# A change to a kernel

A Trainium2 kernel in raw Bass. Each change is traced through the code before it is run; then its result is given, and at the end why.

## The inputs

The reference program's inputs, by name, type and shape:

~~~text
x: float32 [16, 64, 128]
ctx_1024: float32 [16, 64, 128]
_lenS2: int32 [16]
mask_BxSxS2_ik0: int32 [16, 64, 64]
L0_xattn_wq: float32 [128, 128]
L0_xattn_bq: float32 [128]
L0_xattn_wk: float32 [128, 128]
L0_xattn_bk: float32 [128]
L0_xattn_wv: float32 [128, 128]
L0_xattn_bv: float32 [128]
L0_xattn_wo: float32 [128, 128]
L0_xattn_bo: float32 [128]
L0_ffn_router_w: float32 [4, 128, 4]
L0_ffn_router_b: float32 [4, 4]
L0_ffn_ln_g: float32 [4, 4, 128]
L0_ffn_ln_b: float32 [4, 4, 128]
L0_ffn_w1: float32 [4, 4, 128, 512]
L0_ffn_b1: float32 [4, 4, 512]
L0_ffn_w2: float32 [4, 4, 512, 128]
L0_ffn_b2: float32 [4, 4, 128]
L1_xattn_Wq: float32 [128, 128]
L1_xattn_bq: float32 [128]
L1_xattn_Wk: float32 [128, 128]
L1_xattn_bk: float32 [128]
L1_xattn_Wv: float32 [128, 128]
L1_xattn_bv: float32 [128]
L1_xattn_Wo: float32 [128, 128]
L1_xattn_bo: float32 [128]
L1_ffn_gate_w: float32 [128, 8]
L1_ffn_gate_b: float32 [8]
L1_ffn_w1: float32 [8, 128, 512]
L1_ffn_b1: float32 [8, 512]
L1_ffn_w2: float32 [8, 512, 128]
L1_ffn_b2: float32 [8, 128]
L2_xattn_wq: float32 [16, 8, 8]
L2_xattn_bq: float32 [16, 8]
L2_xattn_wk: float32 [16, 8, 8]
L2_xattn_bk: float32 [16, 8]
L2_xattn_wv: float32 [16, 8, 8]
L2_xattn_bv: float32 [16, 8]
L2_xattn_wo: float32 [128, 128]
L2_xattn_bo: float32 [128]
L2_ffn_Wr: float32 [128, 8]
L2_ffn_br: float32 [8]
L2_ffn_W1: float32 [8, 128, 512]
L2_ffn_b1: float32 [8, 512]
L2_ffn_W2: float32 [8, 512, 128]
L2_ffn_b2: float32 [8, 128]
L3_xattn_wq: float32 [128, 128]
L3_xattn_wk: float32 [128, 128]
L3_xattn_wv: float32 [128, 128]
L3_xattn_wo: float32 [128, 128]
L3_xattn_bo: float32 [128]
L3_ffn_Wq: float32 [128, 128]
L3_ffn_Wk: float32 [128, 128]
L3_ffn_Wv: float32 [128, 128]
L3_ffn_Wo: float32 [128, 128]
L3_ffn_g1: float32 [128]
L3_ffn_b1: float32 [128]
L3_ffn_g2: float32 [128]
L3_ffn_b2: float32 [128]
L3_ffn_Wg: float32 [128, 8]
L3_ffn_W1: float32 [8, 128, 64]
L3_ffn_W2: float32 [8, 64, 128]
~~~

## The kernel

This version passes the check below. Parts that the changes do not touch are left out, as marked.

~~~python
from contextlib import ExitStack
import concourse.bass as bass
from concourse import mybir
F32 = mybir.dt.float32
I32 = mybir.dt.int32
F32R = mybir.dt.float32r
ALU = mybir.AluOpType
ACT = mybir.ActivationFunctionType
AX = mybir.AxisListType.X
P = 128
BATCH, SEQ = 16, 64
TILES = BATCH * SEQ // P
HEADS, HD = 16, 8
FF = 512
CH = FF // P
EPS = 1e-5
SCALE = HD ** -0.5
NEG_MASK = -1e9 / SCALE
NEG_CACHE = -1e30 / SCALE
CAPACITY = int(1.25 * BATCH * SEQ / 8)
LAYERS0, E0, E8 = 4, 4, 8
CACHE, SELF = 3, 4
SCORES_FIRST = CACHE
GROUPS = [2, 2, 2, 4, 2]
GROUP_BASE = [TILES * sum(GROUPS[:a]) for a in range(5)]
B1_L0, LNG_L0, LNB_L0, B1_L1 = 0, 64, 80, 96
B1_L2, BQ, BK, BV = 128, 160, 166, 172
UNITS = 2 * LAYERS0
HALF = TILES // 2
# ... lines 30 to 34 left out
def build(nc, A, out):
    with ExitStack() as ctx:
        def sb(name, shape, dt=F32):
            return ctx.enter_context(nc.sbuf_tensor(name, shape, dt))
        def sem(name):
            return ctx.enter_context(nc.semaphore(name))
# ... lines 41 to 46 left out
        w1r = [[sb(f"w1r{i}_{n}", [P, FF], F32R) for n in ("hi", "lo")] for i in range(E0)]
        hs = [sb(f"hs{i}", [P, CH, 512]) for i in range(2)]
        w1s = [sb(f"w1s{i}", [P, FF]) for i in range(E0)]
# ... lines 50 to 125 left out
        ps = ctx.enter_context(nc.psum_tensor("ps", [P, 8, 512], F32))
# ... lines 127 to 135 left out
        S = {n: sem(n) for n in names}
        block = ctx.enter_context(nc.Block())
        def shape(a):
            return (4, 4, P) if a == CACHE else (2, 8, SEQ)
        def sview(a, par):
            n, j, k = shape(a)
            b0 = 0 if a == CACHE else 2 * par
            return ps[:, b0:b0 + n, :].rearrange("p i (j k) -> p i j k", k=k)
        tile_values = bankA[:, 2 * P:4 * P]
        def pview(a, par):
            n, j, k = shape(a)
            return prob[par][:, 0:HEADS * k].rearrange("p (i j k) -> p i j k", i=n, k=k)
        def kview(a, par):
            k = shape(a)[2]
            return kbd[par][:, 0:HEADS * k].rearrange("p (s j k) -> p s j k", s=2, k=k)
        def attention_tiles(a, eng, body, extra=None):
            def at(t):
                ok = [t + d if 0 <= t + d < TILES else None for d in (2, 1, 0, -1, 3)]
                body(*ok, t % 2)
                if extra is not None:
                    extra(t)
            for t in range(-3, 1):
                at(t)
            with eng.Fori(0, 2) as pair:
                t = 2 * pair + 1
                body(t + 2, t + 1, t, t - 1, t + 3, 1)
                body(t + 3, t + 2, t + 1, t, t + 4, 0)
            for t in range(5, TILES + 1):
                at(t)
        def V(a, t):
            return TILES * a + t + 1
        def W(a, t, half=1):
            if a == CACHE:
                return TILES * a + 2 * t + half + 1
            return TILES * (a + (a > CACHE)) + t + 1
        def halves(a):
            return [(0, slice(0, 2)), (1, slice(2, 4))] if a == CACHE else [(1, slice(0, 2))]
        def wait(eng, name, value):
            if not isinstance(value, int) or value > 0:
                eng.wait_ge(S[name], value)
        @block.sync
        def _(sp):
            sp.dma_start(ctx_tok[:], A["ctx_1024"].rearrange("b s d -> (b s) d").rearrange("(t p) d -> p t d", p=P)).then_inc(S["in_ctx"], 16)
            for slot, n in enumerate(("wq", "wk", "wv", "wo")):
                sp.dma_start(nat[:, slot, :], A[f"L0_xattn_{n}"]).then_inc(S["in_w0"], 16)
            sp.wait_ge(S["c_rows"], 1)
            sp.dma_start(bt_rows[0:32, 1, :], A["L2_ffn_b1"].rearrange("e (c f) -> (e c) f", f=P)).then_inc(S["in_tab"], 16)
            sp.dma_start(x[:], A["x"].rearrange("b s d -> (b s) d").rearrange("(t p) d -> p t d", p=P)).then_inc(S["in_x"], 16)
            sp.dma_start(len_i[:], A["_lenS2"].partition_broadcast(P)).then_inc(S["in_len"], 16)
            small = [(rbias[:, 0:16], A["L0_ffn_router_b"].rearrange("l e -> (l e)").partition_broadcast(P)),
                     (rw[:, 0:16].rearrange("p (l e) -> p l e", e=E0), A["L0_ffn_router_w"].rearrange("l h e -> h l e")),
                     (b2_l0[:], A["L0_ffn_b2"].rearrange("l e h -> e l h")),
                     (rbias[:, 16:24], A["L1_ffn_gate_b"].partition_broadcast(P)),
                     (rbias[:, 24:32], A["L2_ffn_br"].partition_broadcast(P)),
                     (rw[:, 16:24], A["L1_ffn_gate_w"]), (rw[:, 24:32], A["L2_ffn_Wr"]), (rw[:, 32:40], A["L3_ffn_Wg"]),
                     (b2_l12[:, 0, :], A["L1_ffn_b2"]), (b2_l12[:, 1, :], A["L2_ffn_b2"])]
            small += [(bcast[:, n, :], A[f"L3_ffn_{v}"].partition_broadcast(P)) for n, v in enumerate(("g1", "b1", "g2", "b2"))]
            small += [(bt_rows[0:64, 0, :], A["L0_ffn_b1"].rearrange("l e (c f) -> (l e c) f", f=P)),
                      (bt_rows[64:80, 0, :], A["L0_ffn_ln_g"].rearrange("l e h -> (l e) h")),
                      (bt_rows[80:96, 0, :], A["L0_ffn_ln_b"].rearrange("l e h -> (l e) h")),
                      (bt_rows[96:128, 0, :], A["L1_ffn_b1"].rearrange("e (c f) -> (e c) f", f=P))]
            assert len(small) == SMALL_LOADS
# ... lines 198 to 208 left out
            def expert(w1, w2, e, i):
                sp.dma_start(w1s[i][:], w1[bass.ds(e, 1), :, :].rearrange("o h f -> (o h) f")).then_inc(S[f"in_w1_{i}"], 16)
                sp.dma_start(w2s[i][:], w2[bass.ds(e, 1), :, :, :].rearrange("o f c h -> (o f) c h")).then_inc(S[f"in_w2_{i}"], 16)
            w1_0, w2_0 = A["L0_ffn_w1"].rearrange("l e h f -> (l e) h f"), A["L0_ffn_w2"].rearrange("l e (c f) h -> (l e) f c h", f=P)
# ... lines 213 to 218 left out
            sp.dma_start(w1c[:], A["L3_ffn_W1"].rearrange("e h f -> h e f")).then_inc(S["in_w2nd"], 16)
            sp.dma_start(w2c[:], A["L3_ffn_W2"].rearrange("(c g) f h -> (g f) c h", c=CH)).then_inc(S["in_w2nd"], 16)
            for w1, w2, base in ((A["L1_ffn_w1"], A["L1_ffn_w2"].rearrange("e (c f) h -> e f c h", f=P), STEP_L1),
                                 (A["L2_ffn_W1"], A["L2_ffn_W2"].rearrange("e (c f) h -> e f c h", f=P), STEP_L2)):
# ... lines 223 to 232 left out
        def _(pool):
# ... lines 234 to 274 left out
            pool.wait_ge(S["c_dve"], 1)
            def mult(o, a, b):
                return pool.tensor_tensor(o, a, b, ALU.mult)
            def power(v, s, e, n, name, val):
                pool.wait_ge(S[name + "mv"], val)
                pool.tensor_tensor(e, v, epow[:, TILES:TILES + n], ALU.add).then_inc(S[name + "ve"], 1)
                pool.wait_ge(S[name + "ve"], val)
                pool.tensor_tensor(s, e, epow[:, 0:n], ALU.pow).then_inc(S[name + "rstd"], 1)
            def attention(a, extra):
                def body(f, s, c, p, nn, par):
                    if f is not None:
                        wait(pool, "a_s", W(a, f) - (4 if a == CACHE else 2))
                        if isinstance(f, int) and f == 0:
                            if a < CACHE:
# ... lines 289 to 305 left out
                    if f is not None and a >= CACHE:
                        pool.wait_ge(S["a_qk_sb"], V(a, f))
                        k0 = SEQ if a == CACHE else 0
                        mult(kv[:, :, :, k0:k0 + SEQ], kT[par][:, :, None, :].broadcast_to(full), hm).then_inc(S["a_kbd"], 1)
                    if c is not None and a < CACHE:
                        wait(pool, "a_o", V(a, c) - 2)
                        pool.nop(nofuse=True)
                        pool.tensor_copy(vbd[par][:], values_all[:, bass.ds(c * 2, 2), :, :]).then_inc(S["a_vb"], 1)
                    if c is not None and a == CACHE:
                        wait(pool, "a_o", V(a, c) - 2)
                        pool.nop(nofuse=True)
                        pool.tensor_copy(vca[par][0:SEQ, :, :, 0:HD],
                                         cacheV[:, bass.ds(c * 2, 2), :].rearrange("k b (h d) -> k b h d", d=HD)
                                         ).then_inc(S["a_vpast"], 1)
                attention_tiles(a, pool, body, extra)
            def norm(k, h):
                tiles = slice(HALF * h, HALF * h + HALF)
                power(mv8[:, tiles, 1], rstd8[:, tiles], ve8[:, tiles], HALF, "n_", k + 1)
            def at(steps):
                return lambda t: norm(*steps[t]) if t in steps else None
            attention(0, at({6: (NORM_A, 0), 8: (NORM_U0, 0)}))
            pool.wait_ge(S["in_wt"], 16 * WEIGHT_LOADS)
            for n in range(3):
                mult(nat[:, 4 + n, :].rearrange("p (h d) -> p h d", d=HD), rows8[:, n:n + 1, :].broadcast_to([P, HEADS, HD]),
                     m16[:, :, None].broadcast_to([P, HEADS, HD])).then_inc(S["c_bd"], 1)
            def split_weights(e, n, loads):
                pool.wait_ge(S[f"in_w1_{e}"], loads)
                pool.nop(nofuse=True)
                pool.tensor_scalar(w1r[e][0][:], w1s[e][:], 1.0, None, ALU.mult).then_inc(S["e_whi"], 1)
                pool.wait_ge(S["e_whi"], n + 1)
                pool.tensor_tensor(w1r[e][1][:], w1s[e][:], w1r[e][0][:], ALU.subtract).then_inc(S["e_w"], 1)
            def unit(l, h, last=False):
                v = 2 * l + h
                if h == 0:
                    if not isinstance(l, int) or l > 0:
                        pool.wait_ge(S["e_xe"], 2 * E0 * l)
                        pool.nop(nofuse=True)
                    gb = bt[:, LNG_L0:LNB_L0 + 16].rearrange("p (w l e) -> p w l e", w=2, e=E0)
                    pool.tensor_copy(lay_gb[:], gb[:, :, bass.ds(l, 1), :].rearrange("p w o e -> p w (o e)")
                                     ).then_inc(S["lay_pool"], 1)
                    pool.wait_ge(S["lay_pool"], l + 1)
                pool.wait_ge(S["n_T_sb"], 2 * v + 2)
                for e in range(E0):
                    if e == 2 and not last:
                        norm(v + 3, 1 - h)
                    if h == 0 and (e > 0 or isinstance(l, int) and l == 0):
                        wait(pool, "e_h", CH * (E0 * v + e - E0 + 1))
                        split_weights(e, E0 * l + e, 16 * (l + 1))
                    step = E0 * v + e
                    slot, parts = xe[e % 2], xr[e % 2]
                    wait(pool, "e_h", CH * (step - 1))
                    pool.nop(nofuse=True)
                    for dst in (slot, parts[0]):
                        pool.tensor_scalar(dst[:], xhT[:, 512 * h:512 * h + 512], lay_gb[:, 0, e:e + 1], lay_gb[:, 1, e:e + 1],
                                           ALU.mult, ALU.add).then_inc(S["e_xf"], 1)
                    pool.wait_ge(S["e_xf"], 2 * step + 2)
                    pool.tensor_tensor(parts[1][:], slot[:], parts[0][:], ALU.subtract).then_inc(S["e_xe"], 1)
                if h == 1 and not last:
                    pool.wait_ge(S["e_h"], CH * (E0 * v + 1))
                    split_weights(0, E0 * l + E0, 16 * (l + 2))
            norm(NORM_B, 1)
            def layer_weights(m, base):
                n = LAYERS0 * E0 + E8 * m
                for e in range(2):
                    split_weights(e, n + e, 16 * (LAYERS0 + E8 // 2 * m + 1))
                with pool.Fori(1, E8 // 2) as pair:
                    for i in range(2):
                        pool.wait_ge(S["e_h"], CH * (base + 4 * pair + 2 * i - 2))
                        split_weights(i, n + 2 * pair + i, 16 * (LAYERS0 + E8 // 2 * m + 1) + 16 * pair)
            pool.wait_ge(S["c_b_sb"], 2)
            for h in range(2):
                unit(0, h)
            with pool.Fori(1, LAYERS0 - 1) as l:
                for h in range(2):
                    unit(l, h)
            for h in range(2):
                unit(LAYERS0 - 1, h, last=(h == 1))
            attention(1, at({6: (NORM_L1, 0)}))
            norm(NORM_L1 + 1, 1)
            layer_weights(0, STEP_L1)
            attention(2, at({6: (NORM_L2, 0)}))
            norm(NORM_L2 + 1, 1)
            layer_weights(1, STEP_L2)
            pool.wait_ge(S["c_past"], 4)
            pool.wait_ge(S["k_sb"], 8)
            for s in range(2):
                mult(keys_all[:, s], keys_all[:, s], past_k[:].rearrange("p t k -> p (t k)")).then_inc(S["c_cache"], 1)
            pool.wait_ge(S["in_cv"], 16)
            mult(cacheV[:], cacheV[:], past_v[0:SEQ, :, None].broadcast_to([SEQ, BATCH, P])).then_inc(S["c_cache"], 1)
            pool.wait_ge(S["c_cache"], 3)
            attention(CACHE, at({6: (NORM_MID, 0)}))
# ... lines 397 to 401 left out
        def _(act):
            def copy(o, i):
                return act.activation(o, i, ACT.Copy)
            def ld(dst, src, s):
                act.dma_start(dst, src).then_inc(S[s], 16)
# ... lines 407 to 414 left out
            for g in range(2):
                act.wait_ge(S["c_cT"], g + 1)
                copy(ctxT[:, 512 * g:512 * g + 512], ps[:, 5 + g, :]).then_inc(S["c_c_sb"], 1)
            def weights(g):
                act.wait_ge(S["c_wT"], g + 1)
                slot = [0, 8, 12][g]
                copy(wat[:, slot:slot + 4, :], ps[:, min(g, 1), :].rearrange("p (m n) -> p m n", n=P)
                     ).then_inc(S["c_w_sb"], 1)
            def context_keys(a):
                if a == 0:
                    act.wait_ge(S["c_bT"], 1)
                    copy(bt[:, P:2 * P], bankB[:, 0:P]).then_inc(S["c_b_sb"], 1)
                    act.wait_ge(S["c_b_sb"], 1)
                act.wait_ge(S["k_ps"], a + 1)
                for s in range(2):
                    if a == CACHE:
                        copy(keys_all[:, s], ps[:, s, :]).then_inc(S["k_sb"], 1)
                    else:
                        act.activation(keys_all[:, s], ps[:, s, :], ACT.Identity,
                                       bias=bt[:, BK + 2 * a + s:BK + 2 * a + s + 1]).then_inc(S["k_sb"], 1)
            def context_values(a, groups):
                for g in groups if a < CACHE else ():
                    act.wait_ge(S["v_ps"], 4 * a + g + 1)
                    for half in range(2):
                        r = slice(64 * half, 64 * half + 64)
                        v = ps[r, 2 + g, :].rearrange("p (b c g d) -> p b c g d", b=4, g=2, d=HD)[:, :, :, half, :]
                        last = copy(values_all[r, 4 * g:4 * g + 4, :, (HD + 1) * half:(HD + 1) * half + HD], v)
                    last.then_inc(S["v_sb"], 1)
            def context_bias(a):
                act.wait_ge(S["ob_ps"], a + 1)
                copy(out_bias[:, a, :], ps[:, 0, 0:P]).then_inc(S["ob_sb"], 1)
                if a == 1:
                    copy(bt[:, 0:P], ps[:, 0, P:2 * P]).then_inc(S["c_b_sb"], 1)
            weights(0)
            act.wait_ge(S["c_pool"], 14)
# ... lines 450 to 452 left out
            def attention(a, extra=None):
                def body(f, s, c, p, nn, par):
                    if f is not None:
                        wait(act, "a_s", W(a, f) - (4 if a == CACHE else 2))
                        act.wait_ge(S["a_xT"], V(a, f))
                        turned = bankA[:, 0:P].rearrange("p (b k) -> p b k", b=2)
                        if a == SELF:
                            copy(xnT[par][:], turned[:, :, None, :].broadcast_to([P, 2, 2, SEQ])).then_inc(S["a_xT_sb"], 1)
                        else:
                            copy(xnT[par][:, :, 0, :], turned).then_inc(S["a_xT_sb"], 1)
                    if c is not None:
                        for half, banks in halves(a):
# ... lines 465 to 467 left out
                    if f is not None:
                        if a >= CACHE:
                            wait(act, "a_kbd", V(a, f) - 2)
                        act.wait_ge(S["a_qk"], V(a, f))
                        q = bankA[:, 0:P].rearrange("p (s k) -> p s k", s=2)
# ... lines 473 to 483 left out
                    if s is not None and a >= CACHE:
                        act.wait_ge(S["a_vm"], TILES * (a - CACHE) + s + 1)
                        wait(act, "a_o", V(a, s) - 2)
                        o = 1 - par
                        if a == CACHE:
# ... lines 489 to 497 left out
                    def turned_probs(q):
                        act.wait_ge(S["a_pT"], GROUP_BASE[a] + GROUPS[a] * c + q + 1)
                        copy(probT[:, 4 * q:4 * q + 4, :], ps[:, 4 + q % 2, :].rearrange("p (c n) -> p c n", n=P)
                             ).then_inc(S["a_pT_sb"], 1)
                    def turned_out():
                        if p is not None:
                            act.wait_ge(S["a_oT"], V(a, p))
                            copy(oT[:], bankB[:, 256:384]).then_inc(S["a_oT_sb"], 1)
                    if a == CACHE:
                        turned_out()
                    if c is not None:
                        wait(act, "a_o", V(a, c) - 1)
                        turned_probs(0)
                    if a != CACHE:
# ... lines 512 to 516 left out
            def transposed(count, bank, dst):
                act.wait_ge(S["n_T"], count)
                copy(dst, ps[:, bank, :]).then_inc(S["n_T_sb"], 1)
            def tokens_T(m, g):
                transposed(2 * m + g + 1, 6 + g, xhT[:, 512 * g:512 * g + 512])
                if m < GATE_L3:
                    copy(xr[g][0][:], ps[:, 6 + g, :]).then_inc(S["x_hi"], 1)
            def next_context(a, m):
                def extra(t):
                    if t == 7:
                        context_keys(a + 1)
                    if t == 8:
                        if m is not None:
                            tokens_T(m, 0)
                        context_values(a + 1, range(2))
                return extra
            def gates(m, e, tiles=slice(0, TILES)):
                act.wait_ge(S["g_sub"], m + 1)
                act.activation(g_exp[:, tiles, 0:e], g_exp[:, tiles, 0:e], ACT.Exp).then_inc(S["g_ex"], 1)
            def turned_gates(count, bank, e, half):
                act.wait_ge(S["g_cT"], count)
                copy(combT[0:e, 512 * half:512 * half + 512], ps[0:e, bank, :]).then_inc(S["g_cT_sb"], 1)
            def gates_T(m, e):
                for g in range(2):
                    turned_gates(2 * m - UNITS + g + 1, 6 + g, e, g)
            def hidden(step, parity, col, func, first=False):
                if not first:
                    wait(act, "e_y", step - 1)
                for c in range(CH):
                    act.wait_ge(S["e_h"], 4 * step + c + 1)
                    act.activation(hs[parity][:, c, :], hid[c], func, bias=lay_b1[:, col + c:col + c + 1]).then_inc(S["e_h_sb"], 1)
            def biases(col, n, count, used=None):
                if used is not None:
                    act.wait_ge(S["e_h_sb"], used)
                    act.nop(nofuse=True)
                act.activation(lay_b1[:, 0:n], bt[:, bass.ds(col, n)], ACT.Copy).then_inc(S["lay_act"], 1)
                act.wait_ge(S["lay_act"], count)
            attention(0, next_context(0, None))
            context_values(1, range(2, 4))
            def lead(u, h, part):
                cols = slice(512 * h, 512 * h + 512)
                if part == 0:
                    transposed(2 * u + 1, 6, curT[:, cols])
                    transposed(2 * u + 2, 7, xhT[:, cols])
                elif part == 1:
                    gates(u, E0, slice(HALF * h, HALF * h + HALF))
                else:
                    turned_gates(u + 1, 7, E0, h)
            def unit(l, h, last=False):
                v = 2 * l + h
                if h == 0:
                    biases(B1_L0 + 16 * l, 16, l + 1, None if isinstance(l, int) and l == 0 else CH * E0 * v)
                for e in range(E0):
                    hidden(E0 * v + e, e % 2, e * CH, ACT.Gelu)
                    if e > 0 and not last:
                        lead(v + 1, 1 - h, e - 1)
            lead(0, 0, 0)
            context_bias(1)
            weights(1)
            act.wait_ge(S["c_b_sb"], 2)
            for part in range(1, 3):
                lead(0, 0, part)
            for h in range(2):
                unit(0, h)
            with act.Fori(1, LAYERS0 - 1) as l:
                for h in range(2):
                    unit(l, h)
            for h in range(2):
                unit(LAYERS0 - 1, h, last=(h == 1))
            for a, m, base, table in ((1, GATE_L1, STEP_L1, B1_L1), (2, GATE_L2, STEP_L2, B1_L2)):
                attention(a, next_context(a, m))
                context_values(a + 1, range(2, 4))
                context_bias(a + 1)
                if a == 1:
                    weights(2)
                tokens_T(m, 1)
                laid = LAYERS0 + E8 * (m - GATE_L1) + 1
                biases(table, CH, laid, CH * base)
                gates(m, E8)
                hidden(base, 0, 0, ACT.Relu)
                hidden(base + 1, 1, 0, ACT.Relu)
                gates_T(m, E8)
# ... lines 599 to 602 left out
            def relu(s):
                for c in range(CH):
                    act.wait_ge(S["l3_h"], 4 * s + c + 1)
                    act.activation(hs[s][:, c, :], hid[c], ACT.Relu).then_inc(S["l3_h_sb"], 1)
# ... lines 607 to 614 left out
        def _(pe):
# ... lines 616 to 622 left out
            def weights(g):
                if g == 1:
                    pe.wait_ge(S["c_bd"], 3)
                for m in range(4):
                    last = pe.transpose(ps[:, min(g, 1), m * P:(m + 1) * P], nat[:, 4 * g + m, :], ident[:])
                last.then_inc(S["c_wT"], 1)
            def context_keys(a):
                wk = ident if a == CACHE else wat[:, 4 * a + 1, :]
                if a == 0:
                    pe.wait_ge(S["in_tab"], 16 * 10)
                    pe.transpose(bankB[:, 0:P], bt_rows[:, 1, :], ident[:]).then_inc(S["c_bT"], 1)
                seqs = ctxT[:].rearrange("p (t b k) -> p b t k", b=2, k=SEQ)
                for s in range(2):
                    for b in range(2):
                        last = pe.matmul(ps[64 * b:64 * b + 64, s, :].rearrange("p (t k) -> p t k", k=SEQ),
                                         lhsT=wk[:, 64 * s:64 * s + 64], rhs=seqs[:, b], start=True, stop=True)
                last.then_inc(S["k_ps"], 1)
            def context_values(a, groups):
                for g in groups if a < CACHE else ():
                    for b in range(4 * g, 4 * g + 4):
                        for half in range(2):
                            last = pe.matmul(ps[64 * half:64 * half + 64, 2 + g, (b % 4) * P:(b % 4 + 1) * P],
                                             lhsT=ctxT[:, SEQ * b:SEQ * b + SEQ], rhs=wat[:, 4 * a + 2, :], start=True, stop=True)
                    last.then_inc(S["v_ps"], 1)
            def context_bias(a):
                pe.wait_ge(S["k_sb"], 2 * a + 2)
                if a == 1:
                    pe.transpose(ps[:, 0, P:2 * P], bt_rows[:, 0, :], ident[:])
                if a == 0:
                    pe.wait_ge(S["c_bvw"], 1)
                    pe.wait_ge(S["in_bo"], 16 * 4)
                if a < CACHE:
                    pe.matmul(ps[:, 0, 0:P], lhsT=bv_wide[:, a, :], rhs=wat[:, 4 * a + 3, :], start=True, stop=False)
                pe.matmul(ps[:, 0, 0:P], lhsT=ones[0:1, :], rhs=bo[:, a, :], start=(a == CACHE), stop=True
                          ).then_inc(S["ob_ps"], 1)
            def context_read(a):
                pe.wait_ge(S["k_sb"], 2 * a + 2)
                if a < CACHE:
                    pe.wait_ge(S["v_sb"], 4 * a + 4)
                pe.wait_ge(S["ob_sb"], a + 1)
# ... lines 663 to 669 left out
            def attention(a, extra):
                wq, wk, wv, wo = (wat[:, 4 * a + n, :] for n in range(4))
                def front_x(f, par):
                    pe.wait_ge(S["a_xn"], V(a, f))
                    wait(pe, "a_qk_sb", V(a, f) - 1)
                    if a >= CACHE:
                        wait(pe, "a_v", TILES * (a - CACHE) + f - 1)
                    pe.transpose(bankA[:, 0:P], xn[par][:], ident[:]).then_inc(S["a_xT"], 1)
                def front_qk(f, par):
                    for n, w in enumerate((wq, wk) if a >= CACHE else (wq,)):
                        for s in range(2):
                            for b in range(2):
                                last = pe.matmul(bankA[64 * b:64 * b + 64, n * P + 64 * s:n * P + 64 * s + 64],
                                                 lhsT=w[:, 64 * s:64 * s + 64], rhs=xnT[par][:, b, 0, :], start=True, stop=True)
                    last.then_inc(S["a_qk"], 1)
                def new_values(s, o):
                    for b in range(2):
                        dst = tile_values[:, b * P:(b + 1) * P]
                        if a == CACHE:
                            last = pe.matmul(dst[SEQ:P, :], lhsT=xnT[o][:, b, 0, :], rhs=wv, start=True, stop=True)
                        else:
                            last = pe.matmul(dst, lhsT=xnT[o][:, b, :, :].rearrange("p d k -> p (d k)"), rhs=wv,
                                             start=True, stop=True)
                    last.then_inc(S["a_vm"], 1)
                def score(s, o, between=None):
                    pe.wait_ge(S["a_kbd"], V(a, s))
                    pe.wait_ge(S["a_qk_sb"], V(a, s))
                    if a != CACHE:
                        wait(pe, "a_sub", W(a, s) - 2)
                    kv, (n, j, k) = kview(a, o), shape(a)
                    for i in range(n):
# ... lines 701 to 710 left out
                def turn(c, par, groups):
                    for q in groups:
                        done = GROUP_BASE[a] + GROUPS[a] * c + q
                        if q % 2 == 0:
                            pe.wait_ge(S["a_exp"], W(a, c, q // 2 if a == CACHE else 1))
                        wait(pe, "a_pT_sb", done - 1)
                        for k in range(4):
                            ch = 4 * q + k
                            last = pe.transpose(ps[:, 4 + q % 2, k * P:(k + 1) * P], prob[par][:, ch * P:(ch + 1) * P], ident[:])
                        last.then_inc(S["a_pT"], 1)
                def values(p, o):
# ... lines 722 to 726 left out
                    if a == CACHE:
                        pe.wait_ge(S["a_vpast"], p + 1)
                    wait(pe, "a_res", V(a, p) - 1)
                    chunks = 4 * GROUPS[a]
                    w = HEADS * (HD + 1) // chunks
# ... lines 732 to 737 left out
                def out_T(p):
                    pe.wait_ge(S["a_on"], V(a, p))
                    pe.transpose(bankB[:, 256:384], on[:].rearrange("p h d -> p (h d)"), ident[:]).then_inc(S["a_oT"], 1)
                def out_y(p):
                    pe.wait_ge(S["a_oT_sb"], V(a, p))
                    pe.matmul(bankB[:, 384:512], lhsT=oT[:], rhs=wo, start=True, stop=True).then_inc(S["a_y"], 1)
# ... lines 744 to 772 left out
            def turn_half(src, half, bank):
                for k in range(HALF):
                    last = pe.transpose(ps[:, bank, k * P:(k + 1) * P], src[:, HALF * half + k, :], ident[:])
                last.then_inc(S["n_T"], 1)
            def turn_tokens(k, g):
                pe.wait_ge(S["n_done"], k + 1)
                turn_half(xh, g, 6 + g)
            def next_context(a, k):
                def extra(t):
                    if t == 7:
                        if a == 0:
                            pe.wait_ge(S["in_wt"], 16 * WEIGHT_LOADS)
                        pe.wait_ge(S["a_sub"], W(a, 6))
                        context_keys(a + 1)
                    if t == 8:
                        pe.wait_ge(S["a_sub"], W(a, 7))
                        if k is not None:
                            turn_tokens(k, 0)
                        context_values(a + 1, range(2))
                return extra
            def router(srcT, cols, e, tiles=range(TILES)):
                for k, t in enumerate(tiles):
                    last = pe.matmul(ps[:, 6, k * e:(k + 1) * e], lhsT=srcT[:, t * P:(t + 1) * P], rhs=rw[:, cols],
                                     start=True, stop=True)
                last.then_inc(S["g_logits"], 1)
            def rank():
                pe.wait_ge(S["g_rank"], 1)
                pe.matmul(bankA[:, 64:128], lhsT=tri[:], rhs=g_sel[:].rearrange("p t e -> p (t e)"), start=True, stop=False)
                pe.matmul(bankA[:, 64:128], lhsT=ones[:], rhs=seen[:].rearrange("p t e -> p (t e)"), start=False, stop=True
                          ).then_inc(S["g_rank"], 1)
            def turn_gates(half, bank, e):
                for k in range(HALF):
                    last = pe.transpose(ps[0:e, bank, k * P:(k + 1) * P], comb[:, HALF * half + k, 0:e], ident[:])
                last.then_inc(S["g_cT"], 1)
            def gates_T(m, e):
                pe.wait_ge(S["g_comb"], m + 1)
                for g in range(2):
                    turn_gates(g, 6 + g, e)
                pe.wait_ge(S["g_cT_sb"], 2 * m - UNITS + 2)
            def gated_bias(b2, e, tiles=range(TILES)):
                for k, t in enumerate(tiles):
                    last = pe.matmul(ps[:, 6 + k // 4, (k % 4) * P:(k % 4 + 1) * P], lhsT=combT[0:e, t * P:(t + 1) * P],
                                     rhs=b2, start=True, stop=True)
                last.then_inc(S["g_b2"], 1)
            def hidden(step, slot, split, src, first=False):
                if split is not None:
                    pe.wait_ge(S["e_w"], split)
                w, (hi, lo) = w1r[slot], xr[src]
                for c in range(CH):
                    if not first:
                        wait(pe, "e_h_sb", 4 * step + c - 3)
                    cols = slice(c * P, (c + 1) * P)
                    pe.matmul(hid[c], lhsT=w[0][:, cols], rhs=hi[:], start=True, stop=False)
                    pe.matmul(hid[c], lhsT=w[0][:, cols], rhs=lo[:], start=False, stop=False)
                    pe.matmul(hid[c], lhsT=w[1][:, cols], rhs=hi[:], start=False, stop=True).then_inc(S["e_h"], 1)
            def outputs(step, parity, slot, loads, first=False):
                pe.wait_ge(S["e_h_sb"], 4 * step + 4)
                if loads is not None:
                    pe.wait_ge(S[f"in_w2_{slot}"], loads)
                if not first:
                    wait(pe, "e_acc", step - 1)
                for k in range(4):
                    for c in range(CH):
                        last = pe.matmul(ps[:, 4 + parity, k * P:(k + 1) * P], lhsT=hs[parity][:, c, k * P:(k + 1) * P],
                                         rhs=w2s[slot][:, c, :], start=(c == 0), stop=(c == CH - 1))
                last.then_inc(S["e_y"], 1)
            attention(0, next_context(0, None))
            context_values(1, range(2, 4))
            def lead(u, l, h, part):
                if part == 0:
                    pe.wait_ge(S["n_done"], NORM_U0 + 1 if isinstance(u, int) and u == 0 else u + 3)
                    wait(pe, "g_init", u)
                    turn_half(cur, h, 6)
                    turn_half(xh, h, 7)
                elif part == 1:
                    pe.wait_ge(S["n_T_sb"], 2 * u + 2)
                    router(curT, bass.ds(l * E0, E0), E0, range(HALF * h, HALF * h + HALF))
                else:
                    pe.wait_ge(S["g_comb"], u + 1)
                    turn_gates(h, 7, E0)
            def unit(l, h, last=False):
                v = 2 * l + h
                for e in range(E0):
                    pe.wait_ge(S["e_xe"], E0 * v + e + 1)
                    hidden(E0 * v + e, e, E0 * l + e + 1 if h == 0 else None, e % 2)
                    if e == 0:
                        pe.wait_ge(S["g_cT_sb"], v + 1)
                        pe.nop(nofuse=True)
                        gated_bias(b2_l0[:, bass.ds(l, 1), :].rearrange("e o h -> e (o h)"), E0, range(HALF * h, HALF * h + HALF))
                    if e == 2 and not last:
                        lead(v + 1, l + h, 1 - h, 1)
                    if not (isinstance(v, int) and v == 0 and e == 0):
                        outputs(E0 * v + e - 1, (e - 1) % 2, (e - 1) % E0, 16 * (l + 1) if h == 0 and e > 0
                                else 16 * l if h == 0 else 16 * (l + 1))
                    if e in (1, 3) and not last:
                        lead(v + 1, l + h, 1 - h, e - 1)
# ... lines 869 to 908 left out
                def pair(e, final, base=base, loaded=loaded, split=split):
                    for k in range(4):
                        st = base + 2 * e
                        h = k % 2
                        outputs(st + k, h, k // 2, None if h else loaded + 8 * e)
                        if not (final and k >= 2):
                            hidden(st + k + 2, (k // 2 + 1) % 2, None if h else split + e + k // 2 + 1, h)
# ... lines 916 to 926 left out
            def hidden3(s):
                for c in range(CH):
                    wait(pe, "l3_h_sb", 4 * s + c - 3)
                    pe.matmul(hid[c], lhsT=w1c[:].rearrange("p e f -> p (e f)")[:, c * P:(c + 1) * P],
                              rhs=xhT[:, 512 * s:512 * s + 512], start=True, stop=True).then_inc(S["l3_h"], 1)
# ... lines 932 to 934 left out
            for s in range(2):
                for c in range(CH):
                    k = 4 * s + c
                    wait(pe, "l3_gated", k - 1)
                    pe.matmul(ps[:, 4 + k % 2, :], lhsT=esel[:].rearrange("e g f -> e (g f)")[:, c * P:(c + 1) * P],
                              rhs=combT[:, 512 * s:512 * s + 512], start=True, stop=True).then_inc(S["l3_gate"], 1)
# ... lines 941 to 947 left out
        def _(dve):
            def link(ins, name, value):
                ins.then_inc(S[name], 1)
                dve.wait_ge(S[name], value)
# ... lines 952 to 966 left out
            def attention(a, extra):
# ... lines 968 to 970 left out
                def stats(t, par):
                    link(dve.bn_stats(stat[par][:], src[:, bass.ds(t, 1), :].rearrange("p o d -> p (o d)")), "a_stat", V(a, t))
                    dve.nop(nofuse=True)
                    dve.bn_aggr(mv[par][:], stat[par][:]).then_inc(S["a_mv"], 1)
                def normal(t, par):
                    dve.wait_ge(S["a_mv"], V(a, t))
                    dve.wait_ge(S["a_rstd"], V(a, t))
                    wait(dve, "a_xT", V(a, t) - 2)
                    o = dve.tensor_scalar(xn[par][:], src[:, bass.ds(t, 1), :].rearrange("p o d -> p (o d)"),
                                          mv[par][:, 0:1], rstd[par][:, 0:1], ALU.subtract, ALU.mult)
                    if a == SELF:
                        link(o, "a_aff", 2 * t + 1)
                        link(dve.tensor_tensor(xn[par][:], xn[par][:], bcast[:, 0, :], ALU.mult), "a_aff", 2 * t + 2)
                        o = dve.tensor_tensor(xn[par][:], xn[par][:], bcast[:, 1, :], ALU.add)
                    o.then_inc(S["a_xn"], 1)
# ... lines 986 to 1003 left out
                def shifted(c, par):
                    n, j, k = shape(a)
                    if a > 0 or not isinstance(c, int) or c >= 1:
                        dve.wait_ge(S["a_pT"], GROUP_BASE[a] + (GROUPS[a] * (c - 1) + 1 if not isinstance(c, int) or c >= 1 else 0))
                    for half, banks in halves(a):
                        dve.wait_ge(S["a_max"], W(a, c, half))
                        dve.tensor_tensor(pview(a, par)[:, banks], sview(a, par)[:, banks],
                                          smax[:].rearrange("p (i j) -> p i j", j=j)[:, banks, :, None]
                                          .broadcast_to([P, 2, j, k]), ALU.subtract).then_inc(S["a_sub"], 1)
                def out_norm(p):
                    dve.wait_ge(S["a_o"], V(a, p))
                    o = bankB[:, 0:HEADS * (HD + 1)].rearrange("p (h w) -> p h w", w=HD + 1)
                    link(dve.reciprocal(rsum[:], o[:, :, HD]), "a_rs", V(a, p))
                    dve.tensor_tensor(on[:], o[:, :, 0:HD], rsum[:, :, None].broadcast_to([P, HEADS, HD]), ALU.mult
                                      ).then_inc(S["a_on"], 1)
                def residual(p):
                    dve.wait_ge(S["a_y"], V(a, p))
                    if a != SELF:
                        dve.wait_ge(S["a_bo"], V(a, p))
                    tile = src[:, bass.ds(p, 1), :].rearrange("p o d -> p (o d)")
                    dve.tensor_tensor(tile, bankB[:, 384:512], tile, ALU.add).then_inc(S["a_res"], 1)
# ... lines 1025 to 1041 left out
            def norm_stats(k, src, h):
                tiles = range(HALF * h, HALF * h + HALF)
                for t in tiles:
                    last = dve.bn_stats(stat8[:, t, :], src[:, t, :])
                link(last, "n_stat", k + 1)
                dve.nop(nofuse=True)
                for t in tiles:
                    last = dve.bn_aggr(mv8[:, t, :], stat8[:, t, :])
                last.then_inc(S["n_mv"], 1)
            def norm_apply(k, src, dst, h):
                dve.wait_ge(S["n_rstd"], k + 1)
                for t in range(HALF * h, HALF * h + HALF):
                    last = dve.tensor_scalar(dst[:, t, :], src[:, t, :], mv8[:, t, 0:1], rstd8[:, t:t + 1], ALU.subtract, ALU.mult)
                return last
            def drain_norm(a, k, src, dst, more=None):
                def extra(t):
                    if t == 6:
                        dve.wait_ge(S["a_res"], V(a, HALF - 1))
                        norm_stats(k, src, 0)
                    if t == 7:
                        if k < NORM_L3:
                            norm_apply(k, src, dst, 0).then_inc(S["n_done"], 1)
                        else:
                            norm3(k, 0)
                    if more is not None:
                        more(t)
                return extra
            def norm3(k, h):
                tiles = slice(HALF * h, HALF * h + HALF)
                link(norm_apply(k, cur, xh, h), "n_aff", TILES + 2 + 2 * h)
                for v, op in ((2, ALU.mult), (3, ALU.add)):
                    last = dve.tensor_tensor(xh[:, tiles], xh[:, tiles], bcast[:, v:v + 1, :].broadcast_to([P, HALF, P]), op)
                    if v == 2:
                        link(last, "n_aff", TILES + 3 + 2 * h)
                last.then_inc(S["n_done"], 1)
            def gate(m, e, bias, ranked=False, tiles=slice(0, TILES)):
# ... lines 1078 to 1082 left out
                def chain(ins):
                    n[0] += 1
                    link(ins, "g_ln", GATE_LINKS * m + n[0])
                def wide(v):
                    return v[:, :, None].broadcast_to(full)
                def first_of(values, hot):
                    chain(dve.tensor_reduce(tmp, values, AX, ALU.max))
                    chain(dve.tensor_tensor(key, values, wide(tmp), ALU.is_equal))
                    chain(dve.tensor_tensor(key, key, order[:, None, 0:e].broadcast_to(full), ALU.mult))
                    chain(dve.tensor_reduce(total, key, AX, ALU.max))
                    chain(dve.tensor_tensor(hot, key, wide(total), ALU.is_equal))
# ... lines 1094 to 1099 left out
                chain(dve.tensor_reduce(most, lg, AX, ALU.max))
                dve.tensor_tensor(ex, lg, wide(most), ALU.subtract).then_inc(S["g_sub"], 1)
                first_of(lg, sel)
                chain(dve.scalar_tensor_tensor(out=two, in0=sel, scalar=-3e38, in1=lg, op0=ALU.mult, op1=ALU.add))
# ... lines 1104 to 1111 left out
                else:
                    link(dve.memset(seen[:, 0, :], 0.0), "n_aff", 1)
                    for t in range(1, TILES):
                        link(dve.tensor_tensor(seen[:, t, :], seen[:, t - 1, :], g_sel[:, t - 1, :], ALU.add), "n_aff", t + 1)
                    dve.tensor_tensor(cb, ex, wide(total), ALU.mult).then_inc(S["g_rank"], 1)
                    dve.wait_ge(S["g_rank"], 2)
                    link(dve.tensor_scalar(key, bankA[:, 64:128].rearrange("p (t e) -> p t e", e=e), float(CAPACITY), None,
# ... lines 1119 to 1121 left out
            def gated_sum(step, half, e, dst, parity=None, same=False):
                dve.wait_ge(S["e_y"], step + 1)
                wait(dve, "e_acc", step if same else step - 1)
                for k in range(HALF):
                    t = HALF * half + k
                    last = dve.scalar_tensor_tensor(out=dst[:, t, :],
                                                    in0=ps[:, 4 + (half if parity is None else parity), k * P:(k + 1) * P],
                                                    scalar=comb[:, t, bass.ds(e, 1)], in1=dst[:, t, :],
                                                    op0=ALU.mult, op1=ALU.add)
                last.then_inc(S["e_acc"], 1)
            def first_unit(t):
                if t == 8:
                    dve.wait_ge(S["n_done"], NORM_A + 1)
                    norm_stats(NORM_U0, cur, 0)
            attention(0, drain_norm(0, NORM_A, x, cur, first_unit))
            norm_apply(NORM_U0, cur, xh, 0).then_inc(S["n_done"], 1)
            norm_stats(NORM_B, x, 1)
            norm_apply(NORM_B, x, cur, 1).then_inc(S["n_done"], 1)
            dve.wait_ge(S["n_done"], NORM_B + 1)
            dve.wait_ge(S["in_bias"], 16 * SMALL_LOADS)
            def unit_norm(u, h):
                norm_stats(u + 2, cur, h)
                norm_apply(u + 2, cur, xh, h).then_inc(S["n_done"], 1)
            def unit_gate(u, l, h):
                tiles = slice(HALF * h, HALF * h + HALF)
                gate(u, E0, rbias[:, None, bass.ds(l * E0, E0)], tiles=tiles)
                link(dve.tensor_reduce(g_tmp[:, tiles], comb[:, tiles, 0:E0], AX, ALU.add), "g_csum", u + 1)
            def unit(l, h, last=False):
                v = 2 * l + h
                wait(dve, "e_acc", E0 * v)
                dve.wait_ge(S["g_b2"], v + 1)
                for k in range(HALF):
                    t = HALF * h + k
                    ins = dve.scalar_tensor_tensor(out=cur[:, t, :], in0=cur[:, t, :], scalar=g_tmp[:, t:t + 1],
                                                   in1=ps[:, 6, k * P:(k + 1) * P], op0=ALU.mult, op1=ALU.add)
                link(ins, "g_init", v + 1)
                if not last:
                    unit_norm(v + 1, 1 - h)
                for e in range(E0):
                    gated_sum(E0 * v + e, h, e, cur, parity=e % 2, same=True)
                    if e == 0 and not last:
                        unit_gate(v + 1, l + h, 1 - h)
            unit_gate(0, 0, 0)
            for h in range(2):
                unit(0, h)
            with dve.Fori(1, LAYERS0 - 1) as l:
                for h in range(2):
                    unit(l, h)
            for h in range(2):
                unit(LAYERS0 - 1, h, last=(h == 1))
            dve.wait_ge(S["e_acc"], STEP_L1)
            link(dve.tensor_tensor(x[:], x[:], cur[:], ALU.add), "l0_x", 1)
            for a, m, base in ((1, GATE_L1, STEP_L1), (2, GATE_L2, STEP_L2)):
                k = NORM_L1 + 2 * (m - GATE_L1)
                attention(a, drain_norm(a, k, x, xh))
                norm_stats(k + 1, x, 1)
                norm_apply(k + 1, x, xh, 1).then_inc(S["n_done"], 1)
                for h in range(2):
                    dve.wait_ge(S["n_T_sb"], 2 * m + h + 1)
                    dve.wait_ge(S["x_hi"], 2 * (m - GATE_L1) + h + 1)
                    dve.tensor_tensor(xr[h][1][:], xhT[:, 512 * h:512 * h + 512], xr[h][0][:], ALU.subtract
                                      ).then_inc(S["x_lo"], 1)
                c0 = 16 + 8 * (m - GATE_L1)
                gate(m, E8, rbias[:, None, c0:c0 + 8], ranked=(m == GATE_L1))
                dve.wait_ge(S["g_b2"], m + 1)
                for g in range(2):
                    last = dve.tensor_tensor(x[:, 4 * g:4 * g + 4, :], ps[:, 6 + g, :].rearrange("p (t d) -> p t d", d=P),
# ... lines 1189 to 1196 left out
            def second_half(t):
                if t == -2:
                    norm_stats(NORM_MID + 1, x, 1)
                    norm_apply(NORM_MID + 1, x, cur, 1).then_inc(S["n_done"], 1)
                    dve.wait_ge(S["n_done"], NORM_MID + 2)
# ... lines 1202 to 1205 left out
            for s in range(2):
                for c in range(CH):
                    k = 4 * s + c
                    dve.wait_ge(S["l3_h_sb"], k + 1)
                    dve.wait_ge(S["l3_gate"], k + 1)
                    dve.tensor_tensor(hs[s][:, c, :], ps[:, 4 + k % 2, :], hs[s][:, c, :], ALU.mult).then_inc(S["l3_gated"], 1)
                dve.wait_ge(S["l3_res"], 1)
                dve.wait_ge(S["l3_y"], s + 1)
                dve.tensor_tensor(x[:, 4 * s:4 * s + 4, :], ps[:, 6 + s, :].rearrange("p (t d) -> p t d", d=P),
                                  x[:, 4 * s:4 * s + 4, :], ALU.add).then_inc(S["l3_x"], 1)
SMALL_LOADS = 18
WEIGHT_LOADS = 16
GATE_LINKS = 17
def kernel(**inputs):
# ... lines 1220 to 1225 left out
    for name, value in inputs.items():
        a = _np.ascontiguousarray(value)
        arrays[f"in_{name}_dram"] = a
        aps[name] = nc.dram_tensor(f"in_{name}_dram", a.shape, _mybir.dt.from_np(a.dtype), kind="ExternalInput").ap()
    shape = tuple(inputs["x"].shape)
    o = nc.dram_tensor("out_0_dram", shape, _mybir.dt.from_np(_np.dtype("float32")), kind="ExternalOutput").ap()
# ... lines 1232 to 1235 left out
~~~

## The check

Each version is built for the chip and then run in the instruction-level simulator with its race detector on. The run must end, and the outputs must be finite and agree with the reference within bounds. A version can fail by a data race, a semaphore race, a deadlock, NaN or inf, wrong values, a read of memory that it has not written, or a refusal by the build. The simulator fills memory that was never written with NaN and refuses most reads of bytes that still belong to an earlier tile.

## Change 1, to the kernel above

~~~diff
--- before.py
+++ after.py
@@ -170,6 +170,12 @@
             return TILES * (a + (a > CACHE)) + t + 1
         def halves(a):
             return [(0, slice(0, 2)), (1, slice(2, 4))] if a == CACHE else [(1, slice(0, 2))]
+        def split_ahead(l, h, e, last):
+            if h == 0 and e < 2:
+                return l, e + 2
+            if h == 1 and e >= 2 and not last:
+                return l + 1, e - 2
+            return None
         def wait(eng, name, value):
             if not isinstance(value, int) or value > 0:
                 eng.wait_ge(S[name], value)
@@ -331,7 +337,7 @@
             def split_weights(e, n, loads):
                 pool.wait_ge(S[f"in_w1_{e}"], loads)
                 pool.nop(nofuse=True)
-                pool.tensor_scalar(w1r[e][0][:], w1s[e][:], 1.0, None, ALU.mult).then_inc(S["e_whi"], 1)
+                pool.tensor_copy(w1r[e][0][:], w1s[e][:]).then_inc(S["e_whi"], 1)
                 pool.wait_ge(S["e_whi"], n + 1)
                 pool.tensor_tensor(w1r[e][1][:], w1s[e][:], w1r[e][0][:], ALU.subtract).then_inc(S["e_w"], 1)
             def unit(l, h, last=False):
@@ -348,9 +354,6 @@
                 for e in range(E0):
                     if e == 2 and not last:
                         norm(v + 3, 1 - h)
-                    if h == 0 and (e > 0 or isinstance(l, int) and l == 0):
-                        wait(pool, "e_h", CH * (E0 * v + e - E0 + 1))
-                        split_weights(e, E0 * l + e, 16 * (l + 1))
                     step = E0 * v + e
                     slot, parts = xe[e % 2], xr[e % 2]
                     wait(pool, "e_h", CH * (step - 1))
@@ -360,9 +363,6 @@
                                            ALU.mult, ALU.add).then_inc(S["e_xf"], 1)
                     pool.wait_ge(S["e_xf"], 2 * step + 2)
                     pool.tensor_tensor(parts[1][:], slot[:], parts[0][:], ALU.subtract).then_inc(S["e_xe"], 1)
-                if h == 1 and not last:
-                    pool.wait_ge(S["e_h"], CH * (E0 * v + 1))
-                    split_weights(0, E0 * l + E0, 16 * (l + 2))
             norm(NORM_B, 1)
             def layer_weights(m, base):
                 n = LAYERS0 * E0 + E8 * m
@@ -568,9 +568,17 @@
                     biases(B1_L0 + 16 * l, 16, l + 1, None if isinstance(l, int) and l == 0 else CH * E0 * v)
                 for e in range(E0):
                     hidden(E0 * v + e, e % 2, e * CH, ACT.Gelu)
+                    if split_ahead(l, h, e, last):
+                        weights_hi(*split_ahead(l, h, e, last))
                     if e > 0 and not last:
                         lead(v + 1, 1 - h, e - 1)
+            def weights_hi(l, e):
+                act.wait_ge(S[f"in_w1_{e}"], 16 * (l + 1))
+                act.nop(nofuse=True)
+                copy(w1r[e][0][:], w1s[e][:]).then_inc(S["e_whi"], 1)
             lead(0, 0, 0)
+            weights_hi(0, 0)
+            weights_hi(0, 1)
             context_bias(1)
             weights(1)
             act.wait_ge(S["c_b_sb"], 2)
@@ -1148,6 +1156,8 @@
                 link(dve.tensor_reduce(g_tmp[:, tiles], comb[:, tiles, 0:E0], AX, ALU.add), "g_csum", u + 1)
             def unit(l, h, last=False):
                 v = 2 * l + h
+                if h == 0 and not (isinstance(l, int) and l == 0):
+                    weights_lo(l, 1)
                 wait(dve, "e_acc", E0 * v)
                 dve.wait_ge(S["g_b2"], v + 1)
                 for k in range(HALF):
@@ -1158,9 +1168,16 @@
                 if not last:
                     unit_norm(v + 1, 1 - h)
                 for e in range(E0):
+                    if e > 0 and split_ahead(l, h, e - 1, last):
+                        weights_lo(*split_ahead(l, h, e - 1, last))
                     gated_sum(E0 * v + e, h, e, cur, parity=e % 2, same=True)
                     if e == 0 and not last:
                         unit_gate(v + 1, l + h, 1 - h)
+            def weights_lo(l, e):
+                dve.wait_ge(S["e_whi"], E0 * l + e + 1)
+                dve.tensor_tensor(w1r[e][1][:], w1s[e][:], w1r[e][0][:], ALU.subtract).then_inc(S["e_w"], 1)
+            weights_lo(0, 0)
+            weights_lo(0, 1)
             unit_gate(0, 0, 0)
             for h in range(2):
                 unit(0, h)
~~~

### Trace

1. The diff, hunk by hunk.
 - `split_ahead(l, h, e, last)` is a Python helper. For h=0 it maps e=0,1 to (l,2),(l,3). For h=1 and not last it maps e=2,3 to (l+1,0),(l+1,1).
 - Pool `split_weights`: the high part becomes `tensor_copy` into `w1r[e][0]`.
 - Pool `unit`: both `split_weights` calls go, with their waits on `e_h`, `in_w1_*` and `e_whi`, and their increments of `e_whi` and `e_w`.
 - ScalarE `unit`: after each `hidden`, `weights_hi` copies `w1s[e]` to `w1r[e][0]` and increments `e_whi`. Two calls precede the units.
 - VectorE `unit`: `weights_lo(l, 1)` at the start when h=0 and l is not the integer 0.
 - VectorE `unit` loop: `weights_lo` before `gated_sum` for e>0 where `split_ahead(l, h, e - 1, last)` returns a pair. It is defined below, with calls (0,0) and (0,1) before `unit_gate(0, 0, 0)`; it increments `e_w`.

2. Operand legality. `copy(w1r[e][0][:], w1s[e][:])` is an SBUF-to-SBUF activation into F32R, and `copy(xr[g][0][:], ps[...])` already writes F32R from ScalarE. The VectorE subtract mixes F32 and F32R SBUF inputs, as the `xr[h][1]` subtract does. Both inputs start at partition 0, so the quadrant warning of the Trainium skill's VectorE page does not arise. The pool `tensor_copy` is SBUF only. All are legal on what is printed.

3. Names. `weights_hi` and `weights_lo` are defined after `unit` in the same function but before the first call of `unit`, so the closures resolve. `e` is always a Python integer, so `S[f"in_w1_{e}"]` resolves too. Closed.

4. Counts of `e_whi`. ScalarE issues (0,0),(0,1); then each layer gives (l,2),(l,3) in h=0 and (l+1,0),(l+1,1) in h=1, except the last. That makes 4+4+4+4=16, in the order 4l+e+1. The first pool call in `layer_weights` has n=16 and waits for 17, which its own increment supplies. The VectorE calls also total 16 in the same order, which matches `E0 * l + e + 1`.

5. Does ScalarE overwrite `w1r[e][0]` while TensorE reads it? `weights_hi(l+1, 0)` follows `hidden(4v+2)` with v=2l+1, whose last wait is `e_h` >= 4(4v+2)+4. Slot 0 was last read at step 4v, and the Trainium skill's TensorE page states that matmuls complete in program order. Slot 1 is rewritten after step 4v+3, with its last read at 4v+1. Slot 2 of the next layer is rewritten after the following unit's step 0, and slot 3 after its step 1. All of these are behind. The write of `w1r[e][1]` waits on `e_whi`, which follows the same `e_h` waits; the counted matmul is the third, which reads `w[1]`. No overwrite hazard here.

6. Are the first loads present? `weights_hi(0, 0)` waits for `in_w1_0` >= 16. The loop that issues the sync loads, with its reload waits, is left out, so nothing is concluded about reload order.

7. Start-up order. VectorE reaches `weights_lo(0, 0)` after the NORM_B apply, and needs `e_whi` >= 1. ScalarE provides it after `lead(0, 0, 0)`, which needs `n_T` 1 and 2 from TensorE. Those need `n_done` >= NORM_U0+1, already incremented by VectorE. There is no loop at this point, and `e_w` reaches 2.

8. Who needs `e_w`=3, and when? In TensorE `unit(0, 0)` the call is `hidden(E0 * v + e, e, E0 * l + e + 1 if h == 0 else None, e % 2)`. Step 0 waits for 1, step 1 for 2, step 2 for 3. With the pool call removed, the only source of the third increment is VectorE's `weights_lo(0, 2)`. Pool's later increments come in `layer_weights`, after attention 1.

9. Where does VectorE issue `weights_lo(0, 2)`? At e=1, through `split_ahead(0, 0, 0, False)` = (0,2). Trip e=0 comes first in full: `gated_sum(0, 0, 0, cur, parity=0, same=True)`, then `unit_gate(1, 0, 1)`, because e == 0 and not last. The question is whether `unit_gate(1, ...)` can finish before `e_w` is 3.

10. `gated_sum(0)` needs `e_y` >= 1. TensorE issues `outputs(0)` at e=1 after `hidden(1)`, which needs only `e_w` >= 2. That runs.

11. `unit_gate(1, 0, 1)` calls `gate`, partly left out. Its input is the router's logits for unit 1. The router runs in TensorE `lead(v + 1, l + h, 1 - h, 1)`, under `if e == 2 and not last`, which stands after `hidden(2)`. `hidden(2)` starts with `pe.wait_ge(S["e_w"], 3)`.

12. There is a second dependence. `gate` increments `g_sub`, and ScalarE's `gates` takes the Exp and increments `g_ex`. That Exp for unit 1 is in `lead(1, 1, 1)` at e=2, after ScalarE's `hidden(2)`, which waits for `e_h` >= 9. TensorE cannot give that count before `e_w` reaches 3. `gate` later forms `cb` from `ex`, and `unit_gate` then reduces `comb`. The exact wait lines inside `gate` are left out, but its inputs do not exist until TensorE passes step 2.

13. The cycle closes: VectorE in `unit_gate(1)` needs logits from TensorE's e=2 lead; TensorE is held in `hidden(2)` for `e_w`=3; `e_w`=3 sits behind `unit_gate(1)` in VectorE's own stream. ScalarE has already given `e_whi`=3 after `hidden(0)`, so the high part is ready and only the order on VectorE blocks. In the earlier code pool made this increment in its own stream, free of `unit_gate`.

14. Other places. In h=1 units `split` is None, so TensorE does not wait on `e_w`, and `weights_lo(l+1, 0)` at e=3 would close no loop. For layers 1 to 3 the (l,2) call has the same cycle, but unit(0,0) stops first.

15. Weighing. The counts, overwrite order and operands hold as printed. The cycle of step 13 does not depend on timing, since each engine's stream is fixed and it arises in the first unit. The only way round it would be a `gate` that waits for nothing, which would contradict its use of the logits and of the Exp. The forecast is a hang with TensorE at `e_w` >= 3, VectorE inside the gate, and ScalarE and pool waiting behind them.

Verdict before the run: it deadlocks (chance of passing: 3 in 100).

### Result

The version deadlocked.

~~~text
DeadlockException: Deadlock detected!
simulate(): machine quiescent with 23 timeline(s) still parked — deadlock:
  core 0 I-1554: parked on SemWait { wait: SyncWait { sync_type: semaphore, id: 195, ant_name: Some("e_h"), wait_mode: sem_ge_imm, wait_value: Some(9), wait_reg: None }, receive_overhead_ns: 8 }
  core 0 I-3390: parked on SemWait { wait: SyncWait { sync_type: semaphore, id: 192, ant_name: Some("e_w"), wait_mode: sem_ge_imm, wait_value: Some(3), wait_reg: None }, receive_overhead_ns: 12 }
  core 0 I-438: parked on SemWait { wait: SyncWait { sync_type: semaphore, id: 195, ant_name: Some("e_h"), wait_mode: sem_ge_imm, wait_value: Some(12), wait_reg: None }, receive_overhead_ns: 8 }
  core 0 I-7353: parked on SemWait { wait: SyncWait { sync_type: semaphore, id: 170, ant_name: Some("g_logits"), wait_mode: sem_ge_imm, wait_value: Some(2), wait_reg: None }, receive_overhead_ns: 7 }
[cut]
~~~

## Trying a fix

Step 13 found it: TensorE is parked on `e_w` 3, VectorE likely on `g_logits` 2 inside `gate`, ScalarE on `e_h` 9, pool on `e_h` 12; the list is cut. The repair must issue `weights_lo(l, 2)` before `unit_gate`, in every layer.

~~~diff
--- before.py
+++ after.py
@@ -1157,6 +1157,4 @@
             def unit(l, h, last=False):
                 v = 2 * l + h
-                if h == 0 and not (isinstance(l, int) and l == 0):
-                    weights_lo(l, 1)
                 wait(dve, "e_acc", E0 * v)
                 dve.wait_ge(S["g_b2"], v + 1)
@@ -1169,7 +1167,7 @@
                     unit_norm(v + 1, 1 - h)
                 for e in range(E0):
-                    if e > 0 and split_ahead(l, h, e - 1, last):
-                        weights_lo(*split_ahead(l, h, e - 1, last))
                     gated_sum(E0 * v + e, h, e, cur, parity=e % 2, same=True)
+                    if split_ahead(l, h, e, last):
+                        weights_lo(*split_ahead(l, h, e, last))
                     if e == 0 and not last:
                         unit_gate(v + 1, l + h, 1 - h)
~~~

After `gated_sum(0)` VectorE needs only `e_whi` 3, which ScalarE gives after `hidden(0)`, so `e_w` 3 precedes `unit_gate`. The call for (l+1,1) now ends the h=1 unit instead of opening the next, so the order and the total of 16 stay. The waits on `e_y` in ScalarE's `hidden` cover the earlier outputs of each reloaded slot. The left-out reload waits of the sync engine are the remaining risk, and a modest one. Chance of passing: 85 in 100.

The patched version passed the check.

The pass confirms the repair of the deadlock at the printed check, including the reload waits that the forecast left open; the patched version was not run on a chip. The patch cures the fault in every layer and keeps the split across ScalarE and VectorE. It gives up one freedom: `unit_gate` now stands behind `weights_lo(l, 2)`. Removing the leading `weights_lo(l, 1)` avoids a second call; no run tested the two hunks apart.

## Why change 1 failed

The rule comes from the code: an engine's stream is in order, so a wait holds everything behind it, including an increment that another engine needs to satisfy that wait.

A chip would hang too (not run): the Trainium skill's hang page names unsatisfiable semaphore waits as a cause.

The trace in hindsight. Steps 8, 9, 11 and 13 decided it, and the deadlock bears them out.

Step 1 is false in "after each `hidden`": `weights_hi` runs only where `split_ahead` returns a pair, which is after two of the four steps of each unit and never in the last unit. Step 4 counts it rightly, so nothing later rests on the slip.

Step 10 is false in "needs only `e_w` >= 2": `hidden(1)` also follows `e_xe` >= 2 and waits for `e_h_sb` 1 to 4. All of these can be met, so the finding stands.

Steps 11 and 12 inferred the gate's waits from left-out lines. The parked wait on `g_logits` is likely the first of them, while the wait on the Exp stays unseen. Step 6 left the reload order open; the deadlock did not test it, but the patched version passed with it.

To carry over. When work that feeds another engine's semaphore moves to an in-order engine, list the waits already ahead of it there. Check whether any of them needs, directly or through other engines, the consumer to get past the very wait that the moved work satisfies.
